# A change to a kernel

A Trainium2 kernel in raw Bass. Each change is traced through the code before it is run; then its result is given, and at the end why.

## The inputs

From the reference program:

~~~python
kernel_name = 'mk_conv_attn_hybrid_d4_conv_nhwc768_r4_7e69f8'
~~~

The reference program's inputs, by name, type and shape:

~~~text
x: float32 [8, 16, 16, 192]
L0_conv_qkv_w: float32 [192, 576]
L0_conv_qkv_b: float32 [576]
L0_conv_proj_w: float32 [192, 192]
L0_conv_proj_b: float32 [192]
L0_conv_rel_pos_h: float32 [27, 16]
L0_conv_rel_pos_w: float32 [27, 16]
L0_conv_norm1_w: float32 [192]
L0_conv_norm1_b: float32 [192]
L0_conv_norm2_w: float32 [192]
L0_conv_norm2_b: float32 [192]
L0_conv_fc1_w: float32 [192, 768]
L0_conv_fc1_b: float32 [768]
L0_conv_fc2_w: float32 [768, 192]
L0_conv_fc2_b: float32 [192]
L1_conv_w_qkv: float32 [192, 576]
L1_conv_b_qkv: float32 [576]
L1_conv_w_proj: float32 [192, 192]
L1_conv_b_proj: float32 [192]
L1_conv_rel_pos_h: float32 [63, 16]
L1_conv_rel_pos_w: float32 [63, 16]
L2_attn_W_kqv: float32 [192, 576]
L2_attn_b_kqv: float32 [576]
L2_attn_W_proj: float32 [192, 192]
L2_attn_b_proj: float32 [192]
L2_ffn_router_w: float32 [8, 192]
L2_ffn_w1: float32 [8, 512, 192]
L2_ffn_w2: float32 [8, 192, 512]
L3_attn_w_qkv: float32 [192, 576]
L3_attn_w_out: float32 [192, 192]
L3_attn_b_out: float32 [192]
L3_ffn_w_router: float32 [4, 192]
L3_ffn_gamma1: float32 [192]
L3_ffn_beta1: float32 [192]
L3_ffn_w1: float32 [1344, 192]
L3_ffn_b1: float32 [1344]
L3_ffn_w2: float32 [384, 960]
L3_ffn_b2: float32 [384]
~~~

## The kernel

This version passes the check below. Parts that the changes do not touch are left out, as marked.

~~~python
from contextlib import ExitStack
import numpy as np
import concourse.bass as bass
from concourse import mybir
F32 = mybir.dt.float32
BF16 = mybir.dt.bfloat16
ALU = mybir.AluOpType
ACT = mybir.ActivationFunctionType
AX = mybir.AxisListType
B, HH, WW, D = 8, 16, 16, 192
NTOK = HH * WW
HEADS, HD = 12, 16
QUADS, QH = 3, 4
IMGS = 2
TURNS = B // IMGS
T = IMGS * NTOK
TT = T // 128
CH = 96
WS = 14
# ... lines 20 to 22 left out
EDGE = NTOK - INNER
BLOCK = NPAD // 2
EB = 2 * WS
MLP = 4 * D
# ... lines 27 to 45 left out
        self.name, self.scale, self.rel, self.pad, self.causal = name, scale, rel, pad, causal
        self.dense = not rel
        self.rows_of = (0, 0, 1) if self.dense else (0, 1, 2)
        self.mark = (HD, 0, HD) if self.dense else (HD, HD, HD)
        self.noted = (0, 2, 0) if self.dense else (0, 1, 0)
# ... lines 51 to 68 left out
        self.back = {u: 2 - 2 * i for units in seconds for i, u in enumerate(units)}
        self.last = {b: max([u for u, c in self.front.items() if c == b], default=-1) for b in (0, 2)}
L0 = Attn("l0", HD ** -0.5, rel=WS, pad=True, merge=True)
L1 = Attn("l1", HD ** -0.5, rel=HH, merge=True)
L2 = Attn("l2", HD ** -0.5, causal=True, merge=True)
L3 = Attn("l3", D ** -0.5)
L4 = Attn("l4", HD ** -0.5)
LAYERS = L0, L1, L2, L3
# ... lines 77 to 91 left out
class Signals:
    def __init__(self, nc, ctx, loop, names, per):
        self.sem = {n: ctx.enter_context(nc.semaphore(f"{loop}_{n}")) for n in names}
        self.per = {n: per.get(n, 1) for n in names}
        self.made = dict.fromkeys(names, 0)
class Port:
    def __init__(self, signals):
# ... lines 99 to 104 stand in the diff
        self.turn, self.coming, self.rounds, self.looping = turn, coming, rounds, looping
        self.starting = False
        self.seen["dve_step"] = 0
    def next(self, name, n=1):
        self.seen[name] += n
        return self.s.sem[name], self.rounds * self.s.per[name] + self.seen[name]
    def passed(self, name, n):
        self.seen[name] += n
# ... lines 113 to 116 left out
    def to(self, name, n):
        return self.next(name, self.base[name] + n - self.seen[name])
# ... lines 119 to 121 left out
    def adds(self, name):
        self.s.made[name] += self.looping
        return self.s.sem[name], 1
    def own(self, name):
        self.seen[name] += 1
        return self.s.sem[name], self.seen[name]
# ... lines 128 to 141 stand in the diff
    for piece in plan:
        if piece in at:
            attend(piece, at[piece])
            at[piece] += 1
        elif sides[piece] is not None:
            next(sides[piece], None)
def start_a(q, run, jobs):
    first, a1, a2, a3 = jobs
    for _ in first(q, 0):
        pass
    run(q, L0, 0, START_A, n=first(q, 1))
def round_a(q, run, jobs, more):
    first, a1, a2, a3 = jobs
    run(q, L0, 1, WITH_A1_L0, c=a1(q, 0))
    run(q, L1, 0, WITH_A1_L1, c=a1(q, 1))
    run(q, L1, 1, WITH_A2, c=a2(q, 0))
    run(q, L2, 0, WITH_A2, c=a2(q, 1))
    run(q, L2, 1, WITH_A3_L2, c=a3(q, 0), n=first(q, 0) if more else None)
    if more:
        run(q, L0, 0, WITH_A3_L0, c=a3(q, 1), n=first(q, 1))
# ... lines 162 to 164 left out
    for _ in started[0]:
        pass
    for _ in range(FIRST_HOPS):
        next(started[1], None)
    run(q, L3, 0, PLAIN, n=started[1])
# ... lines 170 to 183 left out
    run(q, L3, 1, WITH_B1_NEXT, c=b1(q, 0), n=ahead[0])
    run(q, L4, 0, WITH_B1_HIDDEN, c=b1(q, 1), n=ahead[1], h=hidden(q, 0))
    run(q, L4, 1, WITH_B2_HIDDEN, c=b2(q, 0), h=hidden(q, 1))
    if more:
        run(q, L3, 0, WITH_B2_NEXT, c=b2(q, 1), n=ahead[1])
    else:
        for _ in b2(q, 1):
# ... lines 191 to 193 left out
def by_window(z, packed):
    parts = [(slice(0, WS), slice(0, WS), 0), (slice(0, WS), slice(WS, WW), INNER),
             (slice(WS, HH), slice(0, WW), INNER + EB)]
    out = []
    for hs, ws, at in parts:
        n = (hs.stop - hs.start) * (ws.stop - ws.start)
        if len(z.shape) == 2:
            out.append((z.rearrange("p (h w) -> p h w", h=HH)[:, hs, ws],
                        packed[:, at:at + n].rearrange("p (h w) -> p h w", h=hs.stop - hs.start)))
        else:
            out.append((z.rearrange("p s (h w) -> p s h w", h=HH)[:, :, hs, ws],
                        packed[:, :, at:at + n].rearrange("p s (h w) -> p s h w", h=hs.stop - hs.start)))
    return out
def program(nc, a, out, per):
    with ExitStack() as ctx:
        def sb(name, *shape, dt=F32):
            return ctx.enter_context(nc.sbuf_tensor(name, list(shape), dt))
        def sem(name):
            return ctx.enter_context(nc.semaphore(name))
# ... lines 213 to 220 stand in the diff
        qt = sb("qt", 128, IMGS, QUADS, NTOK)
        kz = sb("kz", 128, IMGS, QUADS, NTOK)
        qm = sb("qm", 128, QUADS, NTOK)
        relt = sb("relt", 128, IMGS, QUADS, NTOK)
# ... lines 225 to 228 left out
        neg = sb("neg", 128, 3, 2, 128)
# ... lines 230 to 245 left out
        gm = sb("gm", 128, TT)
# ... lines 247 to 253 stand in the diff
        ones16 = sb("ones16", 128, 1, dt=BF16)
# ... lines 255 to 260 left out
        zone = sb("zone", 128, 4248)
# ... lines 262 to 277 left out
        seen, lens, own0, ends, room, base, hop, own, at, early = (small[:, 32 * n:32 * n + 32] for n in range(10))
        xts = ring[0:CH, 768:768 + 3 * 256].rearrange("p (i c t) -> p i c t", i=3, c=2)
        hds = ring[:, 1536:1536 + 3 * I2].rearrange("p (i m t) -> p i m t", i=3, m=4)
        yst = zone[:, 512:512 + 4 * D].rearrange("p (i d) -> p i d", i=4)
        lx = zone[:, z0:z0 + 772].rearrange("p (i d) -> p i d", i=TT)
# ... lines 283 to 289 stand in the diff
        q3, k3 = (lw[:, i * 1536:(i + 1) * 1536].rearrange("p (i s t) -> p i s t", i=IMGS, s=QUADS) for i in range(2))
        v3 = lw[:, 3072:4608].rearrange("p (i k h d) -> p i k h d", i=IMGS, k=2, h=HEADS)
# ... lines 292 to 300 left out
        rw = sb("rw", 128, 2 * E2 * I2)
# ... lines 302 to 310 left out
        both = sb("both", 128, ALL, E2)
# ... lines 312 to 319 left out
        slot0 = sb("slot0", 128, E2)
# ... lines 321 to 330 stand in the diff
        vpad = sb("vpad", 98, HEADS, VW)
# ... lines 332 to 336 left out
        ps = ctx.enter_context(nc.psum_tensor("ps", [128, 8, 512], F32))
# ... lines 338 to 345 left out
        tabled, turned, xts_ready, up_mm, hds_ready, down_mm, y_ready, combined = (sem(n) for n in (
# ... lines 347 to 375 left out
        def _(sp):
# ... lines 377 to 391 left out
            sp.wait_ge(sa.sem["proj_mm"], (TURNS - 1) * 3 * IMGS + 2 * IMGS)
# ... lines 393 to 425 left out
        def _(pe):
            def mm(o, w, m, start=True, stop=True):
                return pe.matmul(o, w, m, start=start, stop=stop)
            def fill(o):
                mm(o.rearrange("p (f k) -> p f k", f=2), ident[:, :], ident[:, :].unsqueeze(1).to_broadcast([128, 2, 128]))
            def paired(q, l, im):
                qb, kb, vb = bufs[l.name]
                n = len(l.units)
                valued = []
                def first_scores(u, at):
                    kind, i = l.units[u]
                    b = l.front[u]
                    s = i // 2
                    for j in range(2):
# ... lines 440 to 448 left out
                        half = at // 2 if l.rel else at
# ... lines 450 to 460 left out
                def second_scores(u, at):
                    kind, i = l.units[u]
                    b = l.back[u]
                    s = i // 2
                    for j in range(2):
                        r0 = 32 * (2 * (i % 2) + j)
                        r, rr = slice(r0, r0 + 32), slice(r0, r0 + 32)
                        half = at // 2 if l.rel else at
# ... lines 469 to 491 left out
                def scores(k):
# ... lines 493 to 497 left out
                    for u in backs:
# ... lines 499 to 505 left out
                        if same and q.behind("exp_done", same[-1] + 1):
                            pe.wait_ge(*q.to("exp_done", same[-1] + 1))
# ... lines 508 to 515 left out
                    for at in range(max(parts1 + parts2)):
                        for u, parts in zip(fronts, parts1):
                            if at < parts:
                                last = first_scores(u, at)
                                if at == parts - 1:
                                    last.then_inc(*q.adds("sc_mm"))
                        for u, parts in zip(backs, parts2):
                            if at < parts:
                                last = second_scores(u, at)
                                if at == parts - 1:
                                    last.then_inc(*q.adds("st_mm"))
                def shift(s):
# ... lines 528 to 539 stand in the diff
                            last = mm(ps[32 * j:32 * j + 32, bank, t0 + c0:t0 + NTOK], vb[:, im, k, s * QH + j, :],
                                      pk[:, (2 * s + j // 2) % 4, j % 2, k, 0:NTOK - c0], k == 0, k == 1)
                        if l.pad and k == 0:
# ... lines 543 to 546 left out
                    last.then_inc(*q.adds("pv_mm"))
                def warm():
# ... lines 549 to 555 stand in the diff
                    if kind == "S":
                        if k == 0:
                            if l.rel:
                                pe.wait_ge(*q.next("strips_ready"))
                            if l.pad:
                                pe.wait_ge(*q.next("packed"))
# ... lines 562 to 577 left out
            def flip(q, z, im):
                for c in range(2):
                    for i in range(2):
                        last = pe.transpose(ps[0:CH + 1, 6 + c, i * 128:(i + 1) * 128],
                                            z[:, 2 * im + i, c * CH:c * CH + CH + 1], ident[:, :])
                last.then_inc(*q.adds("turned"))
# ... lines 584 to 636 left out
            def first_a(q, im):
# ... lines 638 to 657 left out
                pe.wait_ge(*q.next("n_xt1"))
# ... lines 659 to 668 stand in the diff
                pe.wait_ge(chosen, n)
                o = ps[:, 7, NTOK:NTOK + (t1 - t0) * E2]
# ... lines 671 to 688 left out
            def gate_logits(q, w, im):
                n = w.shape[2]
                pe.wait_ge(*q.next("xt_ready"))
                for i in range(2):
                    t0 = im * NTOK + i * 128
                    for c in range(2):
                        last = mm(ps[:, 6, i * n:(i + 1) * n], xt[0:CH, c, t0:t0 + 128], w[:, c, :], c == 0, c == 1)
# ... lines 696 to 702 stand in the diff
                yield
                xi = xt[:, :, im * NTOK:(im + 1) * NTOK]
                pe.wait_ge(*q.next("xt0_ready"))
                pe.wait_ge(*q.next("xt1_ready"))
                for k, bank in enumerate((6, 7, 6)):
                    if k == 2:
                        pe.wait_ge(*q.next("h_ready"))
# ... lines 710 to 713 left out
                    last.then_inc(*q.adds("fc1_mm"))
                    yield
                pe.wait_ge(*q.next("h_ready"))
                for i in range(2):
                    o = ps[:, 7, i * D:(i + 1) * D]
                    for m in range(NM):
                        if i == 0 and m == 4:
                            pe.wait_ge(*q.next("h_ready"))
# ... lines 722 to 729 left out
                mm(ps[0:CH, 6, NTOK:NTOK + 2], ggrp[:, :], gst[:, 0, :]).then_inc(*q.adds("stat_mm"))
                yield
                pe.wait_ge(*q.next("stat_ready"))
                mm(ps[0:CH, 6, NTOK + 2:NTOK + 4], ggrp[:, :], gst[:, 1, :]).then_inc(*q.adds("stat_mm"))
# ... lines 734 to 741 left out
                pe.wait_ge(*q.next("xt0_ready"))
# ... lines 743 to 749 stand in the diff
                yield
# ... lines 751 to 757 stand in the diff
                yield
                yield from gate_logits(q, rout[:, :, 0:E2], im)
                pe.wait_ge(*q.next("gate_in"))
                yield
            def first_b(q, im):
# ... lines 763 to 795 left out
                value_rows(L3, xp, v_bank).then_inc(*q.adds("n_v_mm"))
# ... lines 797 to 801 left out
            def hidden_b(q, im):
                xi = xt[:, :, im * NTOK:(im + 1) * NTOK]
                for k, bank in enumerate((2, 3, 2)):
                    if k == 2:
                        pe.wait_ge(*q.next("h_ready"))
# ... lines 807 to 810 left out
                    last.then_inc(*q.adds("fc1_mm"))
# ... lines 812 to 835 stand in the diff
                yield
                yield from gate_logits(q, rout[:, :, E2:E2 + E3], im)
# ... lines 838 to 860 left out
                pe.wait_ge(*q.next("xt_ready"))
                quad_b(L4, xi, 0, 6, 0)
                quad_b(L4, xi, 1, 6, NTOK).then_inc(*q.adds("q_mm"))
                quad_b(L4, xi, 2, 7, 0)
                quad_b(L4, xi, 3, 7, NTOK).then_inc(*q.adds("k_mm"))
                yield
                pe.wait_ge(*q.next("q_ready"))
                value_rows(L4, xi, 6).then_inc(*q.adds("v_mm"))
# ... lines 869 to 875 stand in the diff
                    rows_i = slice(i * 128, (i + 1) * 128)
                    for m in range(4):
                        mm(o, h[:, m, rows_i], ffn2[:, m, 0, :], m == 0, False)
# ... lines 879 to 887 stand in the diff
            pe.wait_ge(ld_qkv, 16 * len(loads_qkv))
# ... lines 889 to 903 left out
            def turn(k):
# ... lines 905 to 955 left out
            q.stage(TURNS - 1)
# ... lines 957 to 963 stand in the diff
                    c = l.back[b]
                    if q.behind("st_mm", b + 1):
                        act.wait_ge(*q.to("st_mm", b + 1))
                    if i >= 4:
                        if q.behind("pv_mm", (i - 4) // 2 + 1):
                            act.wait_ge(*q.to("pv_mm", (i - 4) // 2 + 1))
                    if kind == "pads":
                        dst = pkp[:, i % 4].rearrange("p j k q -> p j (k q)")
                        src = ps[0:BLOCK, c:c + 2, 0:2 * EDGE]
                    elif l.causal:
                        dst = pk[:, i % 4].rearrange("p j k q -> p j (k q)")[:, :, 0:NTOK + 128]
                        src = ps[:, c:c + 2, 0:NTOK + 128]
                    else:
                        dst = pk[:, i % 4].rearrange("p j k q -> p (j k q)")
                        src = ps[:, c:c + 2, :].rearrange("p b k -> p (b k)")
                    act.activation(dst, src, ACT.Exp).then_inc(*q.adds("exp_done"))
                def piece(kind, k):
                    if kind == "S":
                        if k == 0:
                            q.mark()
# ... lines 984 to 1001 stand in the diff
                    .then_inc(*q.adds("gate_exp"))
# ... lines 1003 to 1011 left out
            def keep_xt(q, im):
                act.wait_ge(*q.next("turned"))
                act.activation(xt[:, :, im * NTOK:(im + 1) * NTOK], ps[0:CH + 1, 6:8, 0:NTOK], ACT.Copy)\
                    .then_inc(*q.adds("xt_ready"))
            def keep_values(dst, src):
                return act.activation(dst, src.rearrange("p (i h d) -> p i h d", i=2, h=HEADS), ACT.Copy)
            def qkv_a(q, l, im):
# ... lines 1019 to 1028 left out
                dst = qn[:, :, :] if l.pad else qt[:, im]
# ... lines 1030 to 1039 left out
                keep_values(v[:, im, :, :, 0:HD], ps[:, 7, 0:2 * D]).then_inc(*q.adds("v_ready"))
# ... lines 1041 to 1044 left out
            def first_a(q, im):
# ... lines 1046 to 1051 left out
                ins.then_inc(*q.adds("n_xt0"))
                yield
# ... lines 1054 to 1061 stand in the diff
                act.wait_ge(*q.next("turned"))
                keep_xt0(q, im, 2).then_inc(*q.adds("xt0_ready"))
                yield
                for k, bank in enumerate((6, 7, 6)):
                    act.wait_ge(*q.next("fc1_mm"))
                    act.activation(hid[:, 2 * k:2 * k + 2, :].rearrange("p m t -> p (m t)"), ps[:, bank, :],
                                   ACT.Gelu).then_inc(*q.adds("h_ready"))
# ... lines 1069 to 1077 left out
                               scale=gsc[0:CH, 0:1], bias=gbi[0:CH, 0:1]).then_inc(*q.adds("xt0_ready"))
                yield
# ... lines 1080 to 1087 stand in the diff
                keep_xt(q, im)
# ... lines 1089 to 1096 stand in the diff
                yield
                keep_xt(q, im)
# ... lines 1099 to 1101 left out
            def first_b(q, im):
# ... lines 1103 to 1116 left out
                dense_keys(L3, k3[:, im], ps[:, k_bank, :]).then_inc(*q.adds("n_k_ready"))
# ... lines 1118 to 1121 left out
                keep_values(v3[:, im, :, :, 0:HD], ps[:, v_bank, 0:2 * D]).then_inc(*q.adds("n_v_ready"))
                yield
                yield
            def hidden_b(q, im):
                for k, bank in enumerate((2, 3, 2)):
                    act.wait_ge(*q.next("fc1_mm"))
                    act.activation(hids[im][:, 2 * k:2 * k + 2, :].rearrange("p m t -> p (m t)"), ps[:, bank, :],
                                   ACT.Gelu).then_inc(*q.adds("h_ready"))
                    yield
# ... lines 1131 to 1138 stand in the diff
                yield from gate_exp(q, im)
                for _ in range(3):
# ... lines 1141 to 1144 left out
                dense_keys(L4, kz[:, im], ps[:, 7, :]).then_inc(*q.adds("k_ready"))
                yield
                act.wait_ge(*q.next("v_mm"))
# ... lines 1148 to 1157 stand in the diff
            jobs = first_a, chain_a1, chain_a2, chain_a3
# ... lines 1159 to 1194 left out
        def _(pool):
# ... lines 1196 to 1228 left out
            def add_bias(q, im):
                dst = x[:, 2 * im:2 * im + 2, 0:D]
# ... lines 1231 to 1254 left out
                        pool.wait_ge(sa.sem["pv_mm"], QUADS * (6 * (TURNS - 1) + 2))
# ... lines 1256 to 1302 left out
        def _(dve):
            def norm(q, tiles, src, dst, eps, signal=None):
# ... lines 1305 to 1308 left out
                dve.wait_ge(*q.own("dve_step"))
# ... lines 1310 to 1312 left out
                dve.wait_ge(*q.own("dve_step"))
# ... lines 1314 to 1323 left out
                else:
                    ins.then_inc(*q.adds("dve_step"))
                    dve.wait_ge(*q.own("dve_step"))
            def tiles_of(im):
                return [2 * im, 2 * im + 1]
# ... lines 1329 to 1342 stand in the diff
                    dve.tensor_copy(tri16[:, :], tri[:, :])
                    dve.tensor_copy(ident16[:, :], ident[:, :])
                    dve.tensor_scalar(kpad, kpad, L0.scale, one16[:, 0:1], ALU.mult, ALU.add).then_inc(const_ready, 1)
                def own_step(ins):
                    ins.then_inc(*q.adds("dve_step"))
                    dve.wait_ge(*q.own("dve_step"))
                if l.pad:
                    dve.wait_ge(*q.next("rows_set"))
                for half in range(2):
# ... lines 1352 to 1354 left out
                    bank = ps[:, 7 - half, 0:QUADS * 128]
# ... lines 1356 to 1391 left out
                dve.tensor_copy(query[:, 2, :], ps[:, 7, 0:NTOK]).then_inc(*q.adds("dve_step"))
# ... lines 1393 to 1399 left out
            def paired(q, l, im):
                qb = bufs[l.name][0]
                n = len(l.units)
                def row_max(u):
                    if q.behind("sc_mm", u + 1):
                        dve.wait_ge(*q.to("sc_mm", u + 1))
                    kind, i = l.units[u]
                    s, j0, b = i // 2, 2 * (i % 2), l.front[u]
                    if kind == "pads":
                        dve.tensor_reduce(negp[:, s % 2, j0:j0 + 2], ps[:, b:b + 2, 0:NPAD], AX.X, ALU.max, negate=True)\
                            .then_inc(*q.adds("max_done"))
                        return
                    at = neg[:, l.noted[s]].rearrange("p f (j c) -> p j f c", j=QH)[:, j0:j0 + 2, :, l.mark[s]]
                    if l.causal:
                        dve.tensor_reduce(at[:, :, 0], ps[:, b:b + 2, 0:128], AX.X, ALU.max, negate=True)
                        ins = dve.tensor_reduce(at[:, :, 1], ps[:, b:b + 2, 128:384], AX.X, ALU.max, negate=True)
                    else:
                        ins = dve.tensor_reduce(at, ps[:, b:b + 2, :].rearrange("p j (f k) -> p j f k", f=2), AX.X, ALU.max,
                                                negate=True)
                    if l.pad and j0:
                        ins.then_inc(*q.adds("dve_step"))
                        dve.wait_ge(*q.own("dve_step"))
                        late = neg[:, s % 2, 1, :].rearrange("p (j c) -> p j c", j=QH)[:, :, HD]
                        ins = dve.tensor_tensor(late, late, negp[:, s % 2, :], ALU.min)
                    ins.then_inc(*q.adds("max_done"))
# ... lines 1425 to 1431 stand in the diff
                        if k == 0:
                            q.mark()
                        for u in l.maxima[k]:
                            row_max(u)
                    elif kind == "T":
                        shift(k)
                        if k == QUADS - 1:
                            q.ended(("sc_mm",), n)
                            q.ended(("neg_mm",), QUADS)
                return piece
            def run(q, l, im, plan, **sides):
                play(plan, paired(q, l, im), **sides)
            def residual(q, name, bank, im):
                dve.wait_ge(*q.next(name))
                dst = x[:, 2 * im:2 * im + 2, 0:D]
                return dve.tensor_tensor(dst, ps[:, bank, 0:2 * D].rearrange("p (i d) -> p i d", i=2), dst, ALU.add)
            def first_residual(q, im):
                dve.wait_ge(*q.next("proj_mm"))
                dve.tensor_tensor(x[:, 2 * im:2 * im + 2, 0:D], ps[:, 6, 0:2 * D].rearrange("p (i d) -> p i d", i=2),
                                  image_x(q.turn, im), ALU.add).then_inc(*q.adds("dve_step"))
# ... lines 1452 to 1456 left out
                dve.tensor_reduce(gm[:, i2], lg, AX.X, ALU.max).then_inc(*q.adds("dve_step"))
# ... lines 1458 to 1461 left out
                dve.tensor_reduce(gs[:, i2], ge[:, i2, 0:n], AX.X, ALU.add).then_inc(*q.adds("dve_step"))
# ... lines 1463 to 1478 left out
            def across(query, bank):
                n = query.shape[1]
                dst = query.rearrange("p s (h w) -> p s h w", h=HH)
# ... lines 1482 to 1489 left out
            def normalise(q, part, im, src, dst, to=None):
                dve.wait_ge(*q.next(("rstd_ready", "n_rstd")[part]))
                to = im if to is None else to
# ... lines 1493 to 1497 left out
            def first_a(q, im):
# ... lines 1499 to 1502 left out
                normalise(q, 1, im, turn_x(q.coming), xn, 1 - im).then_inc(*q.adds("n_rows"))
# ... lines 1504 to 1506 left out
                for z, packed in by_window(ps[0:CH + 1, 7, 0:NTOK], xp[:, 1, :]):
                    ins = dve.tensor_scalar(packed, z, cols[:, 1, 0:1], cols[:, 1, 1:2], ALU.mult, ALU.add)
                ins.then_inc(*q.adds("n_xt1"))
# ... lines 1510 to 1518 stand in the diff
                moments(q, 0, im, x, 1e-5)
                yield
                normalise(q, 0, im, x, xn).then_inc(*q.adds("rows_ready"))
                yield
                dve.wait_ge(*q.next("turned"))
# ... lines 1524 to 1530 left out
                dve.wait_ge(biased, IMGS * q.turn + im + 1)
                residual(q, "fc2_mm", 7, im).then_inc(*q.adds("rows_ready"))
                yield
                dve.wait_ge(*q.next("turned"))
# ... lines 1535 to 1537 left out
                dve.wait_ge(*q.own("dve_step"))
# ... lines 1539 to 1546 left out
                dve.tensor_tensor(gbi[0:CH, :], gst[:, 0, :], gmean, ALU.subtract).then_inc(*q.adds("dve_step"))
                dve.wait_ge(*q.own("dve_step"))
                dve.tensor_tensor(gbi[0:CH, :], gbi[0:CH, :], gbi[0:CH, :], ALU.mult).then_inc(*q.adds("dve_step"))
# ... lines 1550 to 1559 left out
                dve.tensor_copy(gsc[0:CH, :], rstd[0:CH, 0:2]).then_inc(*q.adds("dve_step"))
# ... lines 1561 to 1670 left out
            def second_table():
# ... lines 1672 to 1692 left out
                dve.tensor_scalar(table[0:1, 1, FIRST:], own[:, 0:REST], float(4 * D), None, ALU.mult)
# ... lines 1694 to 1705 stand in the diff
                    next(first_listed, None)
                yield
# ... lines 1708 to 1723 stand in the diff
                yield
                yield
            def first_b(q, im):
                dve.sem_inc(*q.adds("waited"))
                dve.wait_ge(gathered[q.coming % 2][im], 16 * 4 * (q.coming // 2 + 1))
                for k in range(2):
# ... lines 1730 to 1735 left out
                    dve.wait_ge(*((q.own("dve_step") if k == 0 else (combined, IMGS * q.coming + im + 1))))
# ... lines 1737 to 1739 left out
                normalise(q, 1, im, turn_x(q.coming), xn).then_inc(*q.adds("n_rows"))
                for _ in range(7):
                    yield
            def hidden_b(q, im):
                for _ in range(4):
# ... lines 1745 to 1752 stand in the diff
                normalise(q, 0, im, x, lx).then_inc(*q.adds("rows_ready"))
# ... lines 1754 to 1757 left out
                dve.wait_ge(*q.next("gate_mm"))
                lg = ps[:, 6, 0:2 * E3].rearrange("p (i e) -> p i e", i=2)
                dve.tensor_reduce(gm[:, i2], lg, AX.X, ALU.max).then_inc(*q.adds("dve_step"))
                dve.wait_ge(*q.own("dve_step"))
                dve.tensor_tensor(gl[:, i2, 0:E3], lg, gm[:, i2].unsqueeze(2).to_broadcast([128, 2, E3]),
                                  ALU.subtract).then_inc(*q.adds("gate_in"))
                normalise(q, 0, im, lx, yb).then_inc(*q.adds("y_normed"))
                dve.wait_ge(*q.next("gate_exp"))
                dve.tensor_reduce(gs[:, i2], ge[:, i2, 0:E3], AX.X, ALU.add).then_inc(*q.adds("dve_step"))
                dve.wait_ge(*q.own("dve_step"))
                dve.reciprocal(gs[:, i2], gs[:, i2]).then_inc(*q.adds("dve_step"))
                dve.wait_ge(*q.own("dve_step"))
# ... lines 1770 to 1791 left out
                dve.wait_ge(*q.own("dve_step"))
                g = gate[:, im]
                dve.tensor_tensor(g, sel[:, :, :], p4[:, :, :], ALU.mult).then_inc(*q.adds("dve_step"))
                dve.wait_ge(*q.own("dve_step"))
                for e in range(E3 - 2, -1, -1):
# ... lines 1797 to 1799 left out
                    dve.wait_ge(*q.own("dve_step"))
# ... lines 1801 to 1809 left out
                yield
# ... lines 1811 to 1821 stand in the diff
                dve.wait_ge(*q.next("ffn2_mm"))
# ... lines 1823 to 1827 left out
                dve.wait_ge(*q.own("dve_step"))
                dve.sem_inc(*q.adds("side_free"))
# ... lines 1830 to 1835 left out
            dve.memset(ones[:, :], 1.0)
# ... lines 1837 to 1849 stand in the diff
            dve.tensor_copy(turned_row[:, :], halves[:, :]).then_inc(rows_known, 1)
# ... lines 1851 to 1859 left out
                dve.sem_clear(q.s.sem["dve_step"])
                round_a(q, run, jobs, True)
            q.stage(TURNS - 1)
            dve.sem_clear(q.s.sem["dve_step"])
            round_a(q, run, jobs, False)
            def route():
                dve.wait_ge(sa.sem["turn_end"], TURNS * IMGS)
# ... lines 1867 to 1890 left out
            def turned_in(k):
# ... lines 1892 to 1911 left out
            qb = Port(sbb)
# ... lines 1913 to 1925 left out
            dve.sem_inc(*q.adds("side_free"))
# ... lines 1927 to 1933 left out
                dve.sem_clear(q.s.sem["dve_step"])
                round_b(q, run, jobs, True)
            q.stage(TURNS - 1)
            dve.sem_clear(q.s.sem["dve_step"])
# ... lines 1938 to 1944 left out
        for s, (block, half) in enumerate(((0, 0), (0, 1), (1, 0))):
# ... lines 1946 to 1967 left out
def by_chunk(w, b=None):
    o = np.zeros((CH + (b is not None), 2, w.shape[1]), np.float32)
    o[0:CH] = w.reshape(2, CH, -1).transpose(1, 0, 2)
# ... lines 1971 to 1976 stand in the diff
    for j in range(QH):
        for axis, table in enumerate((rh, rw)):
# ... lines 1979 to 1982 left out
def constants():
# ... lines 1984 to 1987 left out
    packed = np.concatenate([grid[0:WS, 0:WS].ravel(), grid[0:WS, WS:].ravel(), grid[WS:].ravel()])
# ... lines 1989 to 2019 left out
def kernel(**inputs):
# ... lines 2021 to 2026 left out
    l1 = attention_weights(i["L1_conv_w_qkv"], i["L1_conv_b_qkv"])
# ... lines 2028 to 2034 stand in the diff
    w1t = i["L3_ffn_w1"].T
    l4 = dense_weights(w1t[:, MLP:], i["L3_ffn_b1"][MLP:])
# ... lines 2037 to 2055 left out
    a["moe1"] = i["L2_ffn_w1"].transpose(0, 2, 1).reshape(E2, 2, CH, I2).transpose(0, 2, 1, 3).reshape(E2 * CH, 2, I2)
    a["moe2"] = i["L2_ffn_w2"].transpose(0, 2, 1).reshape(E2, 4, 128, D).transpose(2, 0, 1, 3).reshape(128, E2 * 4 * D)
# ... lines 2058 to 2064 stand in the diff
    for _ in range(2):
        nc = bacc.Bacc("TRN2", target_bir_lowering=False, num_devices=1)
# ... lines 2067 to 2071 left out
~~~

## The check

Each version is built for the chip and then run in the instruction-level simulator with its race detector on. The run must end, and the outputs must be finite and agree with the reference within bounds. A version can fail by a data race, a semaphore race, a deadlock, NaN or inf, wrong values, a read of memory that it has not written, or a refusal by the build. The simulator fills memory that was never written with NaN and refuses most reads of bytes that still belong to an earlier tile.

## Change 1, to the kernel above

~~~diff
--- before.py
+++ after.py
@@ -99,6 +99,7 @@
         self.s = signals
         self.seen = dict.fromkeys(signals.sem, 0)
         self.base = dict(self.seen)
+        self.runs = 0
         self.stage(0, 0)
         self.starting = True
     def stage(self, turn, coming=None, rounds=0, looping=False):
@@ -128,14 +129,14 @@
 NAMES = ["dve_step", "var_ready", "rstd_ready", "gvar_ready", "grstd_ready", "rows_ready", "turned", "xt_ready",
          "xt0_ready", "xt1_ready", "q01_mm", "q01_half", "q2k0_mm", "k12_mm", "v_mm", "q01_ready", "q2k0_ready", "k12_ready",
          "v_ready", "q_mm", "k_mm", "q_ready", "k_ready", "rel_mm", "rows_set", "half_kept", "strips_ready", "packed", "n_var", "n_rstd", "n_rows", "n_turned", "n_xt0",
-         "n_xt1", "sc_mm", "max_done", "neg_mm", "shift_done", "st_mm", "exp_done", "pv_mm", "at_ready", "back_mm",
+         "n_xt1", "sc_mm", "max_done", "neg_mm", "shift_done", "st_mm", "exp_done", "pv_mm", "at_ready", "ou_free",
          "div_done", "proj_mm", "fc1_mm", "h_ready", "fc2_mm", "stat_ready", "stat_mm", "gate_mm", "gate_in",
          "gate_exp", "turn_end", "waited"]
 NAMES_B = ["dve_step", "pool_step", "var_ready", "rstd_ready", "rows_ready", "y_normed", "y_ready", "xg_ready", "turned", "xt_ready",
            "q_mm", "k_mm", "v_mm", "q_ready", "k_ready", "v_ready",
            "n_var", "n_rstd", "n_rows", "n_turned", "n_xt", "n_q_mm", "n_k_mm", "n_v_mm", "n_q_ready",
            "n_k_ready", "n_v_ready", "sc_mm", "max_done", "neg_mm", "shift_done", "st_mm", "exp_done",
-           "pv_mm", "at_ready", "back_mm", "div_done", "proj_mm", "ffn2_mm", "fc1_mm", "h_ready", "gate_mm", "gate_in",
+           "pv_mm", "at_ready", "div_done", "proj_mm", "ffn2_mm", "fc1_mm", "h_ready", "gate_mm", "gate_in",
            "gate_exp", "choice_in", "choice_mm", "side_free", "turn_end", "waited"]
 def play(plan, attend, **sides):
     at = dict.fromkeys("STVW", 0)
@@ -213,8 +214,8 @@
         xall = sb("xall", 128, TURNS * TT, D)
         x = sb("x", 128, TT, D + 1)
         xn = sb("xn", 128, TT, D + 1)
-        ou = sb("ou", 128, QUADS, NTOK)
-        att = sb("att", 128, 2, D + 1)
+        heads_of = sb("heads_of", 128, 2, NTOK)
+        att = sb("att", 128, 2, NTOK)
         xt = sb("xt", CH + 1, 2, T)
         xp = sb("xp", CH + 1, 2, NTOK)
         qn = sb("qn", 128, QUADS, NTOK)
@@ -247,7 +248,7 @@
         gs = sb("gs", 128, TT)
         imp = sb("imp", 128, E2)
         rrun = sb("rrun", 128, E2)
-        rsum = sb("rsum", 128, 2, HEADS)
+        rsum = sb("rsum", 128, QUADS, 8)
         p4 = sb("p4", 128, 2, E3)
         ahead = sb("ahead", 128, E3, 6, 128, dt=BF16)
         ties = sb("ties", 128, 2, NTOK)
@@ -283,7 +284,7 @@
         xg = zone[:, z0 + 772:z0 + 1544].rearrange("p (i d) -> p i d", i=TT)
         yb = zone[:, z0 + 1544:z0 + 2312].rearrange("p (i d) -> p i d", i=TT)
         lw = sb("lw", 128, max(3 * 2 * WL, E2 * 4 * D))
-        wp = sb("wp", CH + 1, len(LAYERS), 2, D)
+        wp = sb("wp", 128, len(LAYERS), 2, D)
         late = sb("late", 128, 4 * WL)
         lw2 = late[0:CH + 1, 0:4 * WD].rearrange("p (l c n) -> p l c n", l=2, c=2)
         xl = late[:, 0:ALL * (D + 1)].rearrange("p (i d) -> p i d", i=ALL)
@@ -321,10 +322,11 @@
         prior = sb("prior", 128, 128)
         fc1 = sb("fc1", CH + 1, 2, MLP)
         fc2 = sb("fc2", 128, NM, D)
+        tokens_a, tokens_b = zone[:, 0:QUADS * NTOK], qn[:, :, :].rearrange("p s t -> p (s t)")
         n2, n3 = 2 * MLP, 2 * MLP + NM * 2 * D
         ffn1 = rw[0:CH + 1, 0:n2].rearrange("p (c n) -> p c n", c=2)
         ffn2 = rw[:, n2:n3].rearrange("p (m f n) -> p m f n", m=NM, f=2)
-        ffn2a = rw[0:CH + 1, n3:n3 + 4 * D].rearrange("p (c f n) -> p c f n", c=2, f=2)
+        ffn2a = rw[:, n3:n3 + 4 * D].rearrange("p (c f n) -> p c f n", c=2, f=2)
         cols = sb("cols", CH + 1, 2, 4)
         gb3 = sb("gb3", 128, 2, D)
         ident = sb("ident", 128, 128)
@@ -528,12 +530,17 @@
                     if q.behind("max_done", l.per * (s + 1)):
                         pe.wait_ge(*q.to("max_done", l.per * (s + 1)))
                     for half in range(2):
-                        last = pe.transpose(ps[:, 5, half * 128:half * 128 + 128], neg[:, l.noted[s], half, :], ident[:, :])
+                        last = pe.transpose(ps[:, 5, NTOK + half * 128:NTOK + half * 128 + 128], neg[:, l.noted[s], half, :],
+                                            ident[:, :])
                     last.then_inc(*q.adds("neg_mm"))
                 def values(s):
                     if q.behind("exp_done", l.per * (s + 1)):
                         pe.wait_ge(*q.to("exp_done", l.per * (s + 1)))
-                    bank, t0 = (4, s * NTOK) if s < 2 else (5, NTOK)
+                    if s == 0:
+                        if q.runs:
+                            pe.wait_ge(*q.next("at_ready"))
+                        q.runs += 1
+                    bank, t0 = (4, s * NTOK) if s < 2 else (5, 0)
                     for k in range(2):
                         c0 = 128 * k if l.causal else 0
                         for j in range(QH):
@@ -549,7 +556,7 @@
                     if len(valued) < 2:
                         fill(ps[:, 4, NTOK:T])
                     elif len(valued) == 2:
-                        fill(ps[:, 5, NTOK:T])
+                        fill(ps[:, 5, 0:NTOK])
                     else:
                         fill(ps[:, 2, 0:NTOK])
                 def piece(kind, k):
@@ -659,10 +666,9 @@
                 yield from qkv_a(q, L0, im)
             def project(q, l, im):
                 for i in range(2):
-                    t0 = im * NTOK + i * 128
                     for c in range(2):
-                        last = mm(ps[:, 6, i * D:(i + 1) * D], xt[:, c, t0:t0 + 128], wp[:, LAYERS.index(l), c, :],
-                                  c == 0, c == 1)
+                        last = mm(ps[:, 6, i * D:(i + 1) * D], att[:, c, i * 128:(i + 1) * 128],
+                                  wp[:, LAYERS.index(l), c, :], c == 0, c == 1)
                 last.then_inc(*q.adds("proj_mm"))
                 yield
             def ranks(t0, t1, n):
@@ -696,7 +702,8 @@
                 last.then_inc(*q.adds("gate_mm"))
                 yield
             def chain_a1(q, im):
-                yield from back(q, im, "after qkv")
+                yield from back(q, "after qkv")
+                attended(q)
                 yield from project(q, L0, im)
                 yield from normed(q)
                 flip(q, xn, im)
@@ -743,7 +750,8 @@
                 pe.wait_ge(*q.next("xt1_ready"))
                 yield from qkv_a(q, L1, im)
             def chain_a2(q, im):
-                yield from back(q, im, "after qkv")
+                yield from back(q, "after qkv")
+                attended(q)
                 yield from project(q, L1, im)
                 yield from normed(q)
                 flip(q, xn, im)
@@ -751,7 +759,8 @@
                 pe.wait_ge(*q.next("xt_ready"))
                 yield from qkv_a(q, L2, im)
             def chain_a3(q, im):
-                yield from back(q, im, "after qkv" if im == 0 or q.turn < TURNS - 1 else None)
+                yield from back(q, "after qkv" if im == 0 or q.turn < TURNS - 1 else None)
+                attended(q)
                 yield from project(q, L2, im)
                 yield from normed(q)
                 flip(q, xl[:, q.turn * TT:(q.turn + 1) * TT, :], im)
@@ -812,24 +821,17 @@
                     yield
                 pe.wait_ge(*q.next("h_ready", 2))
                 yield
-            def back(q, im, free):
+            def back(q, free):
+                yield
                 if free == "after qkv":
                     pe.wait_ge(*q.next("v_ready"))
                 elif free:
                     pe.wait_ge(*q.next(free))
-                pe.wait_ge(*q.next("at_ready"))
-                for i in range(2):
-                    for s in range(QUADS):
-                        last = pe.transpose(ps[:, 6 + i, s * 128:(s + 1) * 128], ou[:, s, i * 128:(i + 1) * 128],
-                                            ident[:, :])
-                last.then_inc(*q.adds("back_mm"))
-                yield
+            def attended(q):
                 pe.wait_ge(*q.next("div_done"))
-                flip(q, att, 0)
-                yield
-                pe.wait_ge(*q.next("xt_ready"))
             def chain_b1(q, im):
-                yield from back(q, im, "after qkv" if im else "side_free")
+                yield from back(q, "after qkv" if im else "side_free")
+                attended(q)
                 yield from project(q, L3, im)
                 pe.wait_ge(*q.next("rows_ready"))
                 flip(q, lx, im)
@@ -869,7 +871,7 @@
                 pe.wait_ge(*q.next("k_ready"))
                 yield
             def chain_b2(q, im):
-                yield from back(q, im, "side_free" if im else "after qkv")
+                yield from back(q, "side_free" if im else "after qkv")
                 h = hids[im]
                 for i in range(2):
                     o = ps[:, 6, i * D:(i + 1) * D]
@@ -879,9 +881,10 @@
                     yield
                     for m in range(4, NM):
                         mm(o, h[:, m, rows_i], ffn2[:, m, 0, :], False, False)
+                    if i == 0:
+                        attended(q)
                     for c in range(2):
-                        t0 = im * NTOK + i * 128
-                        last = mm(o, xt[:, c, t0:t0 + 128], ffn2a[:, c, 0, :], False, c == 1)
+                        last = mm(o, att[:, c, i * 128:(i + 1) * 128], ffn2a[:, c, 0, :], False, c == 1)
                     if i == 1:
                         last.then_inc(*q.adds("ffn2_mm"))
                     yield
@@ -957,7 +960,7 @@
             round_b(q, run, jobs, False)
         @block.scalar
         def _(act):
-            def paired(q, l):
+            def paired(q, l, im):
                 n = len(l.units)
                 def exponents(b):
                     kind, i = l.units[b]
@@ -984,18 +987,20 @@
                         for u in l.tokens[k][1]:
                             exponents(u)
                     elif kind == "V" and k == QUADS - 1:
-                        act.wait_ge(*q.to("pv_mm", QUADS))
-                        quads01 = ps[:, 4, :].rearrange("p (s t) -> p s t", s=2)
-                        quad2 = ps[:, 5, NTOK:T].rearrange("p (s t) -> p s t", s=1)
-                        for dst, src in ((ou[:, 0:2, :], quads01), (ou[:, 2:3, :], quad2)):
-                            for z, packed in by_window(dst, src) if l.pad else [(dst, src)]:
+                        if l.pad:
+                            act.wait_ge(*q.to("pv_mm", QUADS))
+                            if q.runs:
+                                act.wait_ge(*q.next("ou_free"))
+                            q.runs += 1
+                            values = ps[:, 4:6, :].rearrange("p b k -> p (b k)")[:, 0:QUADS * NTOK]
+                            for z, packed in by_window(relt[:, im, :, :], values.rearrange("p (s t) -> p s t", s=QUADS)):
                                 ins = act.activation(z, packed, ACT.Copy)
-                        ins.then_inc(*q.adds("at_ready"))
+                            ins.then_inc(*q.adds("at_ready"))
                         q.ended(("st_mm",), n)
                         q.ended(("pv_mm",), QUADS)
                 return piece
             def run(q, l, im, plan, **sides):
-                play(plan, paired(q, l), **sides)
+                play(plan, paired(q, l, im), **sides)
             def gate_exp(q, im):
                 act.wait_ge(*q.next("gate_in"))
                 act.activation(ge[:, 2 * im:2 * im + 2, :], gl[:, 2 * im:2 * im + 2, :], ACT.Exp)\
@@ -1054,8 +1059,6 @@
                 yield from qkv_a(q, L0, im)
             def chain_a1(q, im):
                 yield
-                keep_xt(q, im)
-                yield
                 yield
                 yield
                 yield
@@ -1080,8 +1083,6 @@
                 yield from qkv_a(q, L1, im)
             def chain_a2(q, im):
                 yield
-                keep_xt(q, im)
-                yield
                 yield
                 yield
                 yield
@@ -1089,8 +1090,6 @@
                 yield
                 yield from qkv_a(q, L2, im)
             def chain_a3(q, im):
-                yield
-                keep_xt(q, im)
                 yield
                 yield
                 yield
@@ -1131,8 +1130,6 @@
                 yield
             def chain_b1(q, im):
                 yield
-                keep_xt(q, im)
-                yield
                 yield
                 keep_xt(q, im)
                 yield
@@ -1148,10 +1145,7 @@
                 keep_values(v[:, im, :, :, 0:HD], ps[:, 6, 0:2 * D]).then_inc(*q.adds("v_ready"))
                 yield
             def chain_b2(q, im):
-                yield
-                keep_xt(q, im)
-                yield
-                for _ in range(4):
+                for _ in range(5):
                     yield
             act.wait_ge(ld_qkv, 16 * len(loads_qkv))
             act.wait_ge(set_up, 1)
@@ -1329,14 +1323,28 @@
             def keep_xt1(im, w):
                 return dve.tensor_scalar(xt[:, 1, im * NTOK:(im + 1) * NTOK], ps[0:CH + 1, 7, 0:NTOK],
                                          cols[:, 1, w:w + 1], cols[:, 1, w + 1:w + 2], ALU.mult, ALU.add)
-            def divide(q):
-                dve.wait_ge(*q.next("back_mm"))
-                z = ps[:, 6:8, 0:QUADS * 128].rearrange("p i (h d) -> p i h d", h=HEADS)
+            def divide(q, l, im):
+                if l.pad:
+                    dve.wait_ge(*q.next("at_ready"))
+                    q.passed("pv_mm", QUADS)
+                    values, read = relt[:, im, :, :].rearrange("p s t -> p (s t)"), "ou_free"
+                else:
+                    dve.wait_ge(*q.next("pv_mm", QUADS))
+                    values, read = ps[:, 4:6, :].rearrange("p b k -> p (b k)")[:, 0:QUADS * NTOK], "at_ready"
+                turned_in = tokens_b if l in (L3, L4) else tokens_a
+                dve.transpose(turned_in, values).then_inc(*q.adds(read))
+                dve.wait_ge(*q.own(read))
+                z = turned_in.rearrange("p (s t d) -> p s t d", s=QUADS, d=32)
                 dve.reciprocal(rsum[:, :, :], z[:, :, :, HD]).then_inc(*q.adds("dve_step"))
                 dve.wait_ge(*q.own("dve_step"))
-                dve.tensor_tensor(att[:, :, 0:D].rearrange("p i (h d) -> p i h d", h=HEADS), z[:, :, :, 0:HD],
-                                  rsum[:, :, :].unsqueeze(3).to_broadcast([128, 2, HEADS, HD]),
-                                  ALU.mult).then_inc(*q.adds("div_done"))
+                share_of = rsum[:, :, :].unsqueeze(3).to_broadcast([128, QUADS, 8, HD])
+                packed = heads_of[:, :, :].rearrange("p c (t g d) -> p c g t d", t=8, g=2)
+                dve.tensor_tensor(packed[:, 0], z[:, 0:2, :, 0:HD], share_of[:, 0:2], ALU.mult)
+                dve.tensor_tensor(packed[:, 1, 0], z[:, 2, :, 0:HD], share_of[:, 2], ALU.mult)\
+                    .then_inc(*q.adds("dve_step"))
+                dve.wait_ge(*q.own("dve_step"))
+                dve.transpose(att[:, :, :].rearrange("p c t -> p (c t)"), heads_of[:, :, :].rearrange("p c t -> p (c t)"))\
+                    .then_inc(*q.adds("div_done"))
             def position_sums(q, l, im):
                 if l.pad and q.starting and im == 0:
                     dve.wait_ge(ld_rel, 16 * len(loads_rel))
@@ -1425,7 +1433,7 @@
                 def shift(s):
                     if q.behind("neg_mm", s + 1):
                         dve.wait_ge(*q.to("neg_mm", s + 1))
-                    dve.tensor_tensor(qm[:, s, :], ps[:, 5, 0:NTOK], qb[:, im, l.rows_of[s], :], ALU.add)\
+                    dve.tensor_tensor(qm[:, s, :], ps[:, 5, NTOK:T], qb[:, im, l.rows_of[s], :], ALU.add)\
                         .then_inc(*q.adds("shift_done"))
                 def piece(kind, k):
                     if kind == "S":
@@ -1510,9 +1518,7 @@
                 yield
                 yield from qkv_a(q, L0, im)
             def chain_a1(q, im):
-                divide(q)
-                yield
-                q.passed("turned", 1)
+                divide(q, L0, im)
                 yield
                 yield
                 first_residual(q, im)
@@ -1694,12 +1700,10 @@
                 dve.tensor_scalar(table[0:1, 2, FIRST:], own[:, 0:REST], float(CH), None, ALU.mult)\
                     .then_inc(tabled, 1)
             def chain_a2(q, im):
-                divide(q)
+                divide(q, L1, im)
                 yield
                 if q.turn == TURNS - 1:
                     next(first_listed, None)
-                yield
-                if q.turn == TURNS - 1:
                     next(first_listed, None)
                 yield from later_norm(q, im, False)
                 if q.turn == TURNS - 1:
@@ -1708,16 +1712,15 @@
                 if q.turn == TURNS - 1:
                     next(first_listed, None)
                 yield
-                q.passed("turned", 2)
+                q.passed("turned", 1)
                 yield from qkv_a(q, L2, im)
             def chain_a3(q, im):
-                divide(q)
-                yield
+                divide(q, L2, im)
                 yield
                 yield from later_norm(q, im, True)
                 yield
                 yield
-                q.passed("turned", 2)
+                q.passed("turned", 1)
                 r = probabilities(q, E2, im)
                 dve.tensor_tensor(pall[:, bass.ds(q.turn * TT + 2 * im, 2), :], ge[:, 2 * im:2 * im + 2, :], r,
                                   ALU.mult).then_inc(*q.adds("turn_end"))
@@ -1745,8 +1748,7 @@
                     yield
             def chain_b1(q, im):
                 i2 = slice(2 * im, 2 * im + 2)
-                divide(q)
-                yield
+                divide(q, L3, im)
                 yield
                 first_residual(q, im)
                 moments(q, 0, im, x, 1e-5)
@@ -1811,11 +1813,10 @@
                 yield
             def chain_b2(q, im):
                 i2 = slice(2 * im, 2 * im + 2)
-                divide(q)
+                divide(q, L4, im)
                 yield
                 dve.tensor_tensor(x[:, i2, 0:D], x[:, i2, 0:D], lx[:, i2, 0:D], ALU.add).then_inc(*q.adds("dve_step"))
                 dve.wait_ge(*q.own("dve_step"))
-                yield
                 yield
                 yield
                 yield
@@ -1837,13 +1838,16 @@
             dve.memset(ones16[:, :], 1.0)
             for e in range(E2):
                 dve.memset(order[:, e:e + 1], float(E2 - e))
-            for z in (x, xn, att):
+            for z in (x, xn):
                 dve.memset(z[:, :, D:D + 1], 1.0)
             dve.memset(xt[CH:CH + 1, 0, :], 0.0)
             dve.memset(xp[CH:CH + 1, 0, :], 0.0)
             dve.memset(gsc[CH:CH + 1, :], 1.0)
             dve.memset(gbi[CH:CH + 1, :], 0.0)
             dve.memset(gl[:, :, :], 0.0)
+            spare = heads_of[:, 1, :].rearrange("p (t d) -> p t d", d=32)
+            dve.memset(spare[:, :, HD + 1:], 0.0)
+            dve.memset(spare[:, :, HD:HD + 1], 1.0)
             dve.memset(neg[:, :, :, :], 0.0)
             dve.memset(v[:, :, :, :, HD:VW], 1.0).then_inc(set_up, 1)
             dve.wait_ge(ld_qkv, 16 * len(loads_qkv))
@@ -1971,6 +1975,12 @@
     if b is not None:
         o[CH, 1] = b
     return o
+def by_heads(w, b):
+    o = np.zeros((QH, 2, HD, 2) + w.shape[1:], np.float32)
+    z = w.reshape((QUADS, QH, HD) + w.shape[1:])
+    o[:, 0, :, 0], o[:, 1, :, 0], o[:, 0, :, 1] = z
+    o[0, 1, 0, 1] = b
+    return o.reshape((128, 2) + w.shape[1:])
 def rel_weights(rh, rw, n):
     o = np.zeros((QH, 2, HD, n, QH, 2, RR), np.float32)
     idx = np.arange(n)[:, None] - np.arange(n)[None, :] + n - 1
@@ -2028,7 +2038,7 @@
     perm = np.r_[D:2 * D, 0:D, 2 * D:3 * D]
     l2 = dense_weights(i["L2_attn_W_kqv"][:, perm], i["L2_attn_b_kqv"][perm])
     l3 = dense_weights(i["L3_attn_w_qkv"], None)
-    a["wp"] = np.stack([by_chunk(i[w], i[b]) for w, b in (("L0_conv_proj_w", "L0_conv_proj_b"),
+    a["wp"] = np.stack([by_heads(i[w], i[b]) for w, b in (("L0_conv_proj_w", "L0_conv_proj_b"),
                                                          ("L1_conv_w_proj", "L1_conv_b_proj"),
                                                          ("L2_attn_W_proj", "L2_attn_b_proj"),
                                                          ("L3_attn_w_out", "L3_attn_b_out"))], 1)
@@ -2058,7 +2068,7 @@
     a["ffn1"] = by_chunk(w1t[:, 0:MLP], i["L3_ffn_b1"][0:MLP])
     w2t = i["L3_ffn_w2"].T.reshape(MLP + D, 2, D)
     a["ffn2"] = w2t[0:MLP].reshape(MLP // 128, 128, 2, D).transpose(1, 0, 2, 3)
-    a["ffn2a"] = by_chunk(w2t[MLP:].reshape(D, 2 * D), i["L3_ffn_b2"]).reshape(CH + 1, 2, 2, D)
+    a["ffn2a"] = by_heads(w2t[MLP:], i["L3_ffn_b2"].reshape(2, D))
     a["gb3"] = np.broadcast_to(np.stack([i["L3_ffn_gamma1"], i["L3_ffn_beta1"]])[None], (128, 2, D))
     a = {n: np.ascontiguousarray(z) for n, z in a.items()}
     per = {}
~~~

### Trace

1. Hunks in order.
- Port gains `runs`.
- The name lists drop `back_mm`; `ou_free` joins only the A list.
- `ou` goes. `heads_of` and `att` are [128,2,256], `rsum` is [128,3,8], and `wp` and `ffn2a` have 128 rows.
- `tokens_a` is zone columns 0:768; `tokens_b` is flat `qn`.
- PE: the `neg` transposes move to bank 5 columns 256:512 and quad 2's values to bank 5 columns 0:256. `values(0)` waits `at_ready`, and `warm` moves its bank 5 fill.
- PE: `project`, `back`, `attended` and the chains change, and `project` reads `att`.
- ACT: for padded layers it copies values into `relt`; one `keep_xt` per chain goes.
- DVE: `divide` uses two 32x32 transposes, `shift` reads the moved columns, and counts and memsets change.
- Host: `by_heads` builds `wp` and `ffn2a`.

2. Layout into the first transpose. `values` writes `ps[32 * j:32 * j + 32, bank, t0 + c0:...]`. Quad 0 is bank 4 columns 0:256, quad 1 is 256:512, quad 2 is bank 5 0:256. Flattening banks 4:6 and taking 0:768 gives s*256+t for s=0,1,2. The VectorE page of the Trainium skill says its transpose works as independent 32x32 blocks. Block (j, s, t//32) therefore puts token t at partition 32j+t%32, column s*256+(t//32)*32+d. The view `"p (s t d)"` with s=3, t=8, d=32 matches, and d=16 is the exponent sum from the ones in `v`.

3. Division. `share_of` is [128,3,8,16]. `packed[:, 0]` is [128,2,8,16], as is `z[:, 0:2, :, 0:HD]`. `packed[:, 1, 0]` is [128,8,16], as are `z[:, 2, :, 0:HD]` and `share_of[:, 2]`. No operand has more than three free dimensions, and only `divide`'s first instruction reads PSUM, through one input.

4. Is all of `heads_of` written? Chunk 0 takes two groups of 16 in each 32. Chunk 1 takes columns 0:16 of each 32. `spare` sets column 16 to 1.0 and columns 17:32 to 0. All 512 columns have a writer, and the later multiplies never touch the columns set through `spare`.

5. Weights. The second transpose puts heads_of[32j+t%32, c, 32(t//32)+16g+d] at att[32j+16g+d, c, t]. `by_heads` has axes (j, g, d, c): `o[:, 0, :, 0]` is quad 0, `o[:, 1, :, 0]` quad 1, `o[:, 0, :, 1]` quad 2. The bias at `o[0, 1, 0, 1]` is partition 16, chunk 1, where `att` holds 1.0. Other partitions with ones, such as 48, meet zero weights. `z` has head order s*4+j, as `vb[..., s * QH + j, :]` does. For `ffn2a`, b is (2,192) and the result is (128,2,2,192), matching `p (c f n)`. The column end is 3840+768=4608. `rw`'s size constants and the weight loads are left out.

6. Who orders DVE's reads behind its own writes? `dve.transpose(turned_in, values).then_inc(*q.adds(read))`, then `dve.wait_ge(*q.own(read))`. In A with non-padded layers, `read` is `at_ready`. In turn 0, L0's two divides raise `seen` to 2 through `next`. L1 image 0 then makes `own` 3, and its transpose is the third increment. L1 and L2 reach 6. For L0, `ou_free` counts 1 and 2.

7. Does `own` survive later turns? It returns `self.seen[name]` without `rounds * per`. The visible `stage` resets only `dve_step`. If turns are Python iterations with rounds 0, the second turn continues at 7 and is right. If DVE's A turns ran as a hardware loop with a nonzero round, this wait would be at the wrong value. The header at lines 1851 to 1859 is left out. After the repeated body `q.stage(TURNS - 1)` uses rounds 0 with nothing visible advancing `seen`, which fits unrolled turns. Python tests `q.turn == TURNS - 1` and the B index `gathered[q.coming % 2]` fit too. `bass.ds` is neutral at best. This stays a risk rather than a shown fault.

8. Two engines increment `at_ready`: ACT for L0, DVE for the rest. Can they cross? PE waits at the first value piece of run r for r increments of earlier runs. ACT's padded increment follows its `pv_mm` wait, and DVE's follows `pv_mm`. Increment r+1 thus always follows PE's wait for r, so the count is unambiguous.

9. `pv_mm` on DVE: padded divides call `q.passed("pv_mm", QUADS)`, others `next("pv_mm", QUADS)`. L0 moves it 0 to 6; L1 image 0 asks for 9, its third quad. Six runs of three give 18 a turn. In B, L3 asks 3 first on fresh signals.

10. ACT writes `relt[:, im]` after all three `pv_mm`. Those need every exponent, hence every score matmul that read `relt` for that image. DVE's transpose reads it after `at_ready`, and L1's position sums for that image come later in the same chain. The extra `ou_free` wait asks for the previous padded run's transpose, done before this run's chain work completes. Both of its names exist in A, and B has no padded layer.

11. Bank reuse. `values(0)` waits `at_ready`, covering overwrites of banks 4 and 5. The warm fill of bank 5 columns 0:256 happens with two quads valued, after that wait. The fill of bank 4 256:512 with none valued has no wait of its own. The old `back` waited `at_ready` in its first slot; now that slot is empty, and `div_done` comes in the second, or in chain_b2 in the third. Whether a W falls before it and before V0 depends on the plans, which are left out. The `neg` transposes and `shift` both use bank 5 256:512, disjoint from 0:256. The PSUM page warns that a bank and quadrant shared in time collides even at disjoint columns. A PE mark beside DVE's read of quad 2 is therefore possible in principle, also plan-dependent.

12. Could PE's new wait deadlock? The previous run's divide sits in the first c slot. PE's V0 needs it, and DVE needs only earlier score pieces if that slot precedes V0. The slot order is not printed; nothing visible forms a cycle.

13. Counts removed. Each chain loses one flip, one ACT `keep_xt`, one PE `xt_ready` wait, and on DVE one passed `turned`: a1 1 to 0, a2 and a3 2 to 1. The sums agree. Project overwrites bank 6 after `v_ready` or `side_free`, as the removed transposes did. In chain_b2 bank 6 is opened before `attended`, and bank 6 is not used by `divide`.

14. `att` reuse: DVE's next divide follows its waits on `proj_mm` or `ffn2_mm`, incremented after both PE reads of `att`. The two unsignalled and signalled multiplies write before one `dve_step` wait; VectorE's queue is in order, so the wait on the later one serves both. `tokens_b` is `qn`, used by padded L0 only. What else uses zone 0:768 during A is left out.

15. Weighing: layouts, bias row, counts and buffer reuse close on printed lines. The riskiest new access is the reciprocal's read of `turned_in`, closed by `dve.wait_ge(*q.own(read))` provided rounds stay zero. Next is the early fill of bank 4, a possible race only under an unprinted plan. The forecast is a pass, with a data race as the main alternative.

Verdict before the run: it passes the check (chance of passing: 64 in 100).

### Result

The version failed with a data race.

~~~text
PsumBankConflict: PSUM bank conflict (core 0): PE WRITE(ps) and the earlier Activation READ(ps) both use PSUM bank 4, partitions 0-31, and nothing orders them: the earlier instruction is Activation instruction #29 and engine PE is only synchronized with Activation instructions through #26.
Prior Instruction I-11590 : ACT Activation out=[dt.float32@relt_set+224:[[1536, 128], [256, 3], [1, 32]]] in=[dt.float32@ps_set+2272:[[4096, 128], [256, 3], [1, 32]], 0, 1, 0] func=ActivationFunctionType.Copy  update:S[a_at_ready]++1
Current Instruction I-1687 :  PE Matmult out=[dt.float32@ps_set+2304:[[4096, 128], [1, 256]]] in=[dt.float32@ident_set:[[128, 128], [0, 2], [1, 128]], dt.float32@ident_set:[[128, 128], [1, 128]]] start_tensor_calc=True stop_tensor_calc=True tile_size=(128, 128) tile_position=(0, 0) 
~~~

## Trying a fix

Step 11 found it: PE's I-1687 is `fill(ps[:, 4, NTOK:T])`, and Activation #29, I-11590, is L0's copy that signals `at_ready`; PE knows Activation only through #26. A repair must restore `at_ready` in `back`'s first slot. `own(read)` also omits rounds; `next` includes them.

~~~diff
--- before.py
+++ after.py
@@ -537,8 +537,4 @@
                     if q.behind("exp_done", l.per * (s + 1)):
                         pe.wait_ge(*q.to("exp_done", l.per * (s + 1)))
-                    if s == 0:
-                        if q.runs:
-                            pe.wait_ge(*q.next("at_ready"))
-                        q.runs += 1
                     bank, t0 = (4, s * NTOK) if s < 2 else (5, 0)
                     for k in range(2):
@@ -823,4 +819,5 @@
                 yield
             def back(q, free):
+                pe.wait_ge(*q.next("at_ready"))
                 yield
                 if free == "after qkv":
@@ -1334,5 +1331,5 @@
                 turned_in = tokens_b if l in (L3, L4) else tokens_a
                 dve.transpose(turned_in, values).then_inc(*q.adds(read))
-                dve.wait_ge(*q.own(read))
+                dve.wait_ge(*q.next(read))
                 z = turned_in.rearrange("p (s t d) -> p s t d", s=QUADS, d=32)
                 dve.reciprocal(rsum[:, :, :], z[:, :, :, HD]).then_inc(*q.adds("dve_step"))
~~~

The wait returns to the slot where the passing version had it, likely ahead of the fills and of the next `neg` transposes in bank 5. Each chain still consumes one `at_ready`. PE now waits there for DVE's `divide`, which sits in the same slot and needs only earlier pieces, so a deadlock is unlikely. The main risks are another use of zone columns 0:768 and a second bank conflict, both resting on left-out lines. Chance of passing: 69 in 100.

The patched version passed the check.

The run confirms that the order is restored: the patch cures the race, though no chip ran it. "A repair must restore `at_ready` in `back`'s first slot" is too strong: a wait ahead of the run's first write to banks 4 and 5 would also serve. That this slot comes first rests on left-out plans. Given up is the overlap of PE's pieces between that slot and V0 with the previous run's read of banks 4 and 5. After an L0 run that read is ACT's copy, so there PE does not wait for DVE's `divide`, as the try says. The change to `next(read)` was not tested alone; whether `own(read)` was a second fault depends on the left-out lines that set the rounds.

## Why change 1 failed

The PSUM page of the Trainium skill gives the rule: two engines may not use one bank and quadrant at the same time, so a semaphore has to order them. Before the change, `pe.wait_ge(*q.next("at_ready"))` in `back`'s first slot supplied that order. The change moved this wait into `values(0)`, behind the fill that `warm` issues before any quad has its values.

A run on silicon could be harmed: overlap raises `PSUM_COLLISION`, and a fill that lands first overwrites quad 1's columns 480:512 before they are copied.

The trace in hindsight. Step 11 reached the place and then left the matter to the plans. Its opening claim, that the wait in `values(0)` was "covering overwrites of banks 4 and 5", is false, and so is step 15's claim that buffer reuse closes on printed lines: this wait does not stand ahead of every write to the two banks, as step 11's own remark on the bank 4 fill allows.

The data flow shows this for T0, whatever the plans. V0 waits `exp_done`, the exponents wait `st_mm`, and the second scores need the shifted query made from the `neg` transposes in bank 5. T0 thus always precedes V0 and its `at_ready` wait, while whether `max_done` shows that the previous values in bank 5 were read rests on the left-out plans. Step 11 weighed the T0 transposes only against the reads by DVE of quad 2, not against ACT's copy.

Step 13 says each chain loses a passed `turned`; no such printed line is removed from the B chains. Step 12 says that PE's V0 needs the previous run's `divide`; after an L0 run it needs ACT's copy instead.

The failing run did not report a conflict in bank 5, and the patched version passed without one there. Its wait stands in the chain's first slot; that this slot comes before T0 is not shown by a printed line.

To carry over. When a wait that guards a PSUM bank is moved to a later piece, list every access to that bank and quadrant by the waiting engine that the wait used to order, warm-up fills and transposes included, and check that each still comes after the wait or is ordered in another way.
